# Preparation phase: the evacuation of the transposed layer-norm banks is handed from the Vector engine to the Scalar engine, and the interleaving of the first max pieces with the last preparation pieces is shifted

A Trainium2 kernel in raw Bass, reviewed for correctness before it was run.

## The reference

~~~python
import numpy as np
import jax
import jax.numpy as jnp
def _softmax(x, axis=-1):
    return jax.nn.softmax(x, axis=axis)
def _gelu(x):
    return jax.nn.gelu(x, approximate=True)
def _silu(x):
    return jax.nn.silu(x)
def _sigmoid(x):
    return jax.nn.sigmoid(x)
def _layernorm(x, axis=-1, eps=1e-05):
    m = jnp.mean(x, axis=axis, keepdims=True)
    v = jnp.var(x, axis=axis, keepdims=True)
    return (x - m) / jnp.sqrt(v + eps)
def _scatter_add(tgt, idx, src, axis=0):
    return tgt.at[idx].add(src)
def _segment_sum(src, seg, n):
    return jax.ops.segment_sum(src, seg, n)
kernel_name = 'mk_flamingo_gated_d1_seqx_r4_ca9f71'
def setup_inputs(seed: int=0):
    np.random.seed(seed)
    _w = jnp.asarray
    def _rec_inputs():
        import jax
        import jax.numpy as jnp
        _rk = jax.random.key(seed)
        x = -0.0002928 + 1 * jax.random.normal(jax.random.fold_in(_rk, 1), (4, 512, 256), jnp.float32)
        _lenS = 512 - jax.random.randint(jax.random.fold_in(_rk, 7), (4,), 0, max(1, 512 // 4) + 1, jnp.int32)
        _lenS2 = 1601 - jax.random.randint(jax.random.fold_in(_rk, 8), (4,), 0, max(1, 1601 // 4) + 1, jnp.int32)
        _ctx_512P = jax.random.normal(jax.random.fold_in(_rk, 11), (4, 16, 128), jnp.float32)
        _ctx_512c = jax.random.dirichlet(jax.random.fold_in(_rk, 511), 0.3 * jnp.ones((16,), jnp.float32), (4, 1601))
        _ctx_512t = jnp.einsum('bsk,bkd->bsd', _ctx_512c, _ctx_512P)
        _ctx_512t = _ctx_512t * jax.lax.rsqrt(jnp.mean(jnp.square(_ctx_512t)) + 1e-12) * 0.953939
        ctx_512 = 0.00222621 + 0.99962 * (_ctx_512t + 0.3 * jax.random.normal(jax.random.fold_in(_rk, 611), (4, 1601, 128), jnp.float32))
        _g = jax.random.normal(jax.random.fold_in(_rk, 9001), (2, 1), jnp.float32)
        _g = jnp.sign(_g) * jnp.maximum(jnp.abs(_g), 1.0) + (_g == 0) * 1.0
        g_xattn = _g[0]
        g_ffn = _g[1]
        return (x, ctx_512, g_xattn, g_ffn)
    x, ctx_512, g_xattn, g_ffn = _rec_inputs()
    def _L0_xattn_setup():
        import jax, jax.numpy as jnp
        import numpy as np
        B, T, TC, C, CC, H = (2, 512, 128, 256, 128, 16)
        D = C // H
        def _heads(t):
            b, l, _ = t.shape
            return t.reshape(b, l, H, D).transpose(0, 2, 1, 3)
        key = jax.random.key(seed)
        ks = jax.random.split(key, 18)
        w = lambda k, i, o: jax.random.normal(k, (i, o), jnp.float32) / np.sqrt(i).astype(np.float32)
        return {'x': jax.random.normal(ks[0], (B, T, C), jnp.float32), 'cross_input': jax.random.normal(ks[1], (B, TC, CC), jnp.float32), 'Wk': w(ks[2], C, C), 'bk': jnp.zeros((C,), jnp.float32), 'Wq': w(ks[3], C, C), 'bq': jnp.zeros((C,), jnp.float32), 'Wv': w(ks[4], C, C), 'bv': jnp.zeros((C,), jnp.float32), 'Wck': w(ks[5], CC, C), 'bck': jnp.zeros((C,), jnp.float32), 'Wcq': w(ks[6], C, C), 'bcq': jnp.zeros((C,), jnp.float32), 'Wcv': w(ks[7], CC, C), 'bcv': jnp.zeros((C,), jnp.float32), 'Wp': w(ks[8], C, C), 'bp': jnp.zeros((C,), jnp.float32)}
    _L0_xattn_all = _L0_xattn_setup()
    _L0_xattn_in = {k: v for k, v in _L0_xattn_all.items() if k in ('Wk', 'bk', 'Wq', 'bq', 'Wv', 'bv', 'Wck', 'bck', 'Wcq', 'bcq', 'Wcv', 'bcv', 'Wp', 'bp')}
    del _L0_xattn_all
    def _L0_ffn_setup():
        import jax, jax.numpy as jnp
        import numpy as np
        H, I, E_ROUTED, TOP_K = (256, 704, 7, 2)
        B, S = (4, 512)
        def _expert(h, g, u, d):
            return jnp.einsum('...i,hi->...h', jax.nn.silu(h @ g.T) * (h @ u.T), d)
        key = jax.random.key(seed)
        ks = jax.random.split(key, 10)
        sc = 0.02
        return {'x': jax.random.normal(ks[0], (B, S, H), dtype=jnp.float32), 'sg': jax.random.normal(ks[1], (I, H), dtype=jnp.float32) * sc, 'su': jax.random.normal(ks[2], (I, H), dtype=jnp.float32) * sc, 'sd': jax.random.normal(ks[3], (H, I), dtype=jnp.float32) * sc, 'rg': jax.random.normal(ks[4], (E_ROUTED, I, H), dtype=jnp.float32) * sc, 'ru': jax.random.normal(ks[5], (E_ROUTED, I, H), dtype=jnp.float32) * sc, 'rd': jax.random.normal(ks[6], (E_ROUTED, H, I), dtype=jnp.float32) * sc, 'wr': jax.random.normal(ks[7], (E_ROUTED, H), dtype=jnp.float32) * sc, 'rb': jnp.zeros((E_ROUTED,), dtype=jnp.float32)}
    _L0_ffn_all = _L0_ffn_setup()
    _L0_ffn_in = {k: v for k, v in _L0_ffn_all.items() if k in ('sg', 'su', 'sd', 'rg', 'ru', 'rd', 'wr', 'rb')}
    del _L0_ffn_all
    return {'x': x, 'ctx_512': ctx_512, 'g_xattn': g_xattn, 'g_ffn': g_ffn, 'L0_xattn_Wk': _L0_xattn_in['Wk'], 'L0_xattn_bk': _L0_xattn_in['bk'], 'L0_xattn_Wq': _L0_xattn_in['Wq'], 'L0_xattn_bq': _L0_xattn_in['bq'], 'L0_xattn_Wv': _L0_xattn_in['Wv'], 'L0_xattn_bv': _L0_xattn_in['bv'], 'L0_xattn_Wck': _L0_xattn_in['Wck'], 'L0_xattn_bck': _L0_xattn_in['bck'], 'L0_xattn_Wcq': _L0_xattn_in['Wcq'], 'L0_xattn_bcq': _L0_xattn_in['bcq'], 'L0_xattn_Wcv': _L0_xattn_in['Wcv'], 'L0_xattn_bcv': _L0_xattn_in['bcv'], 'L0_xattn_Wp': _L0_xattn_in['Wp'], 'L0_xattn_bp': _L0_xattn_in['bp'], 'L0_ffn_sg': _L0_ffn_in['sg'], 'L0_ffn_su': _L0_ffn_in['su'], 'L0_ffn_sd': _L0_ffn_in['sd'], 'L0_ffn_rg': _L0_ffn_in['rg'], 'L0_ffn_ru': _L0_ffn_in['ru'], 'L0_ffn_rd': _L0_ffn_in['rd'], 'L0_ffn_wr': _L0_ffn_in['wr'], 'L0_ffn_rb': _L0_ffn_in['rb']}
def reference(x, ctx_512, g_xattn, g_ffn, L0_xattn_Wk, L0_xattn_bk, L0_xattn_Wq, L0_xattn_bq, L0_xattn_Wv, L0_xattn_bv, L0_xattn_Wck, L0_xattn_bck, L0_xattn_Wcq, L0_xattn_bcq, L0_xattn_Wcv, L0_xattn_bcv, L0_xattn_Wp, L0_xattn_bp, L0_ffn_sg, L0_ffn_su, L0_ffn_sd, L0_ffn_rg, L0_ffn_ru, L0_ffn_rd, L0_ffn_wr, L0_ffn_rb):
    import jax
    import jax.numpy as jnp
    def _L0_xattn_ref(x, cross_input, Wk, bk, Wq, bq, Wv, bv, Wck, bck, Wcq, bcq, Wcv, bcv, Wp, bp):
        import jax, jax.numpy as jnp
        import numpy as np
        B, T, TC, C, CC, H = (2, 512, 128, 256, 128, 16)
        D = C // H
        def _heads(t):
            b, l, _ = t.shape
            return t.reshape(b, l, H, D).transpose(0, 2, 1, 3)
        scale = np.float32(1.0 / np.sqrt(D))
        q = _heads(x @ Wq + bq)
        k = _heads(x @ Wk + bk)
        v = _heads(x @ Wv + bv)
        att = jnp.einsum('bhqd,bhkd->bhqk', q, k) * scale
        causal = jnp.tril(jnp.ones((T, T), bool))
        att = jnp.where(causal[None, None], att, -jnp.inf)
        y = jnp.einsum('bhqk,bhkd->bhqd', jax.nn.softmax(att, axis=-1), v)
        qc = _heads(x @ Wcq + bcq)
        kc = _heads(cross_input @ Wck + bck)
        vc = _heads(cross_input @ Wcv + bcv)
        attc = jnp.einsum('bhqd,bhkd->bhqk', qc, kc) * scale
        y = y + jnp.einsum('bhqk,bhkd->bhqd', jax.nn.softmax(attc, axis=-1), vc)
        y = y.transpose(0, 2, 1, 3).reshape(x.shape[0], T, C)
        return y @ Wp + bp
    def _L0_ffn_ref(x, sg, su, sd, rg, ru, rd, wr, rb):
        import jax, jax.numpy as jnp
        import numpy as np
        H, I, E_ROUTED, TOP_K = (256, 704, 7, 2)
        B, S = (4, 512)
        def _expert(h, g, u, d):
            return jnp.einsum('...i,hi->...h', jax.nn.silu(h @ g.T) * (h @ u.T), d)
        shared_out = _expert(x, sg, su, sd)
        logits = x @ wr.T + rb
        probs = jax.nn.softmax(logits, axis=-1)
        scores, idx = jax.lax.top_k(probs, TOP_K)
        scores = scores / scores.sum(axis=-1, keepdims=True)
        w = jnp.sum(scores[..., None] * jax.nn.one_hot(idx, E_ROUTED, dtype=x.dtype), axis=-2)
        out = shared_out
        for e in range(E_ROUTED):
            out = out + w[..., e:e + 1] * _expert(x, rg[e], ru[e], rd[e])
        return out
    x = x + jnp.tanh(g_xattn[0]) * _L0_xattn_ref(_layernorm(x, axis=-1), ctx_512, L0_xattn_Wk, L0_xattn_bk, L0_xattn_Wq, L0_xattn_bq, L0_xattn_Wv, L0_xattn_bv, L0_xattn_Wck, L0_xattn_bck, L0_xattn_Wcq, L0_xattn_bcq, L0_xattn_Wcv, L0_xattn_bcv, L0_xattn_Wp, L0_xattn_bp)
    x = x + jnp.tanh(g_ffn[0]) * _L0_ffn_ref(_layernorm(x, axis=-1), L0_ffn_sg, L0_ffn_su, L0_ffn_sd, L0_ffn_rg, L0_ffn_ru, L0_ffn_rd, L0_ffn_wr, L0_ffn_rb)
    return x
_drawn_inputs = setup_inputs
def setup_inputs(seed=0):
    import zlib
    import numpy as np
    out = dict(_drawn_inputs(seed))
    spreads = {'L0_xattn_bk': (0.0, 2.0),
     'L0_xattn_bq': (0.0, 0.757),
     'L0_xattn_bv': (0.0, 0.1),
     'L0_xattn_bck': (0.0, 2.0),
     'L0_xattn_bcq': (0.0, 0.513),
     'L0_xattn_bcv': (0.0, 0.1),
     'L0_xattn_bp': (0.0, 0.1),
     'L0_ffn_rb': (0.0, 0.8)}
    factors = {'L0_ffn_rg': 3.334,
     'L0_ffn_ru': 3.29,
     'L0_ffn_rd': 3.293,
     'L0_ffn_wr': 4.006,
     'L0_ffn_sg': 2.79}
    for name, (base, spread) in spreads.items():
        noise = np.random.default_rng([zlib.crc32(name.encode()), seed]).standard_normal(out[name].shape)
        drawn = base * np.exp(spread * noise) if base else spread * noise
        out[name] = jnp.asarray(drawn.astype(out[name].dtype))
    for name, factor in factors.items():
        out[name] = (out[name] * factor).astype(out[name].dtype)
    return out
~~~

## The kernel before

This version passed the check below.

Parts that the change does not touch are left out, as marked.

~~~python
from contextlib import ExitStack
import numpy as np
import concourse.bass as bass
from concourse import mybir
F32 = mybir.dt.float32
BF16 = mybir.dt.bfloat16
U32 = mybir.dt.uint32
ACT = mybir.ActivationFunctionType
ALU = mybir.AluOpType
AX_X = mybir.AxisListType.X
P = 128
B, T, C = 4, 512, 256
TC, CC = 1601, 128
H, D = 16, 16
NB = 4
NS = NB + 2
NU = B * H
TT = T // P
NT = B * TT
CT = -(-TC // P)
CTAIL = TC - (CT - 1) * P
VT = TT + CT
NE, I = 7, 704
TOP = 2
E8 = NE + 1
CUTS = [(i, min(P, I - i)) for i in range(0, I, P)]
IT = len(CUTS)
WHOLE, REST = divmod(I, P)
SHARED_CUTS = [(i, min(P, I - i)) for i in range(0, I, P)]
assert len(SHARED_CUTS) == IT == WHOLE + 1 and 2 * REST == P
WE = 4 * I + IT * C
NTOK = B * T
NSLOT = (NTOK * TOP + NE * (P - 1)) // P
SHARED = NE
ROUTE_WIDTHS = [P, P, P, NT, E8 * E8, NSLOT, NSLOT + 1, NT, 1]
ROUTE_COLS = sum(ROUTE_WIDTHS)
ROUTE_AT = [(sum(ROUTE_WIDTHS[:i]), sum(ROUTE_WIDTHS[:i + 1])) for i in range(len(ROUTE_WIDTHS))]
SCALE = float(D) ** -0.5
EPS = 1e-5
LOW = -1e30
KROWS = 6 * D
MROWS = 2
VW = 32
CHUNK = 512
NCH = TC // CHUNK
TAIL = TC - NCH * CHUNK
CROSS_PIECES = [("cross", qt, j) for qt in range(TT) for j in range(NCH)]
MAX_PIECES = (CROSS_PIECES[0:1] + [("tail",), ("left", 1)] + CROSS_PIECES[1:4] + [("diag",)] + CROSS_PIECES[4:11]
              + [("left", 3)] + CROSS_PIECES[11:])
NMAX = len(MAX_PIECES)
NDVE = NMAX - 1
DIAG = MAX_PIECES.index(("diag",))
LEFT = {1: [(1, 0), (2, P)], 3: [(3, 0)]}
X, Y = True, False
GROUPS = [[(X, 0, 0), (X, 1, 512)], [(X, 2, 0), (Y, 0, 512)], [(X, 3, 0), (X, 4, 512)], [(X, 5, 0), (Y, 1, 512)],
          [(X, 6, 0), (X, 7, 512)], [(X, 8, 0), (X, 12, 512)], [(X, 9, 0), (X, 10, 512)],
          [(X, 11, 0), (Y, 2, 512), (Y, 3, 768)]]
BUFFER = [0, 1, 2, 3, 4, 5, 2, 3]
BUF_AT = [2048, 3072, 0, 1024, 4096, 5120]
BUF_END = 6144
NG = len(GROUPS)
PHASES = [[(X, 0), (X, 1), (X, 2), (Y, 0)], [(X, 3), (X, 4), (X, 5), (Y, 1)],
          [(X, 6), (X, 7), (X, 8), (X, 12)], [(X, 9), (X, 10), (X, 11), (Y, 2), (Y, 3)]]
NPH = len(PHASES)
EXPS_BY = [2, 4, 6, NG]
MASKS_BY = [1, 2, 2, TT]
MASKED = [(0, 1), (1, 3), (2, 7), (3, 7)]
WHERE = {(c, kt): BUF_AT[BUFFER[g]] + c0 for g, grp in enumerate(GROUPS) for c, kt, c0 in grp}
NR = 4
VR = 2
NQ = 5
CROSS, SELF, REST_SUMS = (0, 1, 2), 3, 4
CPAD = CT * P
KSIZE, QSIZE = (T + CPAD) // 2, T
BACK = 2
DONE = NMAX - BACK
MAXED = NMAX + DONE
NREDUCED = NU * NDVE - (MAXED - 2)
LN_SUMS_AT, LN_STD_AT, LN_ROWS_AT = [15, 20, 20, 20], [10, 15, 15, 15], [8, 11, 11, 11]
def numbered(order):
    out, maxes, scores = [], 0, 0
    for word in order.split():
        if word == "max":
            out.append(("max", maxes))
            maxes += 1
        elif word == "score":
# ... lines 87 to 90 left out
        else:
            out.append((word,))
    assert maxes == NMAX and scores == NG
    return out
PE_ORDER = numbered("max score max score max values3 "
                    "max score max score rows max max max values0 "
                    "max max score max score max max values1 "
                    "spare max score max score max rest values2")
FIRST_SCORES = [item for item in PE_ORDER if item[0] == "score" and item[1] < 2]
FIRST_ORDER = FIRST_SCORES + [item for item in PE_ORDER if item not in FIRST_SCORES]
ENTRIES = [item for item in PE_ORDER if item[0] in ("max", "spare", "rest")]
RING = 3
assert len(ENTRIES) % RING == 0
XN_BANK = [0, 1, 4, 5, 6, 7, 4, 5]
GH = P // D
NGRP = NU // GH
BEGUN = GH - 2
TURNS = NGRP - 1
DENS_IN, RECIP_IN, SUMS_IN, OUT_IN, RECIP_AT = 3, 4, 6, 7, 6
assert GH % NR == 0 and BEGUN >= 2
def group_of(u):
    done = u - BEGUN
    return divmod(done, GH) if 0 <= done < GH * TURNS else (None, None)
def run_steps(step):
    for u in range(NU):
        step(u, u % NR, u > 0, u + 1 < NU, u + 2 < NU, *group_of(u))
FIRST_AHEAD = 16
AHEAD = 10
WARM = 28
TURN_AHEAD = 4
PREP_CHUNKS = [(0, 401), (401, 801), (801, 1201), (1201, 1601)]
def width(cross, kt):
    return T if cross else T - kt * P
def program(nc, a):
    ctx = ExitStack()
    with ctx:
        def sb(name, shape, dt=F32):
            return ctx.enter_context(nc.sbuf_tensor(name, shape, dt))
        def sem(name):
            return ctx.enter_context(nc.semaphore(name))
        q_parts = nc.dram_tensor("q_parts", (NU, D, 3, 2 * T), BF16, kind="Internal").ap()
        k_parts = nc.dram_tensor("k_parts", (NU, D, 3, T + TC), BF16, kind="Internal").ap()
        o_parts = nc.dram_tensor("o_parts", (NU, NQ * VW, T), F32, kind="Internal").ap()
        recip_rows = nc.dram_tensor("recip_rows", (NGRP, 2, GH, T), F32, kind="Internal").ap()
        xn_rows = nc.dram_tensor("xn_rows", (NTOK, C), F32, kind="Internal").ap()
        ps = ctx.enter_context(nc.psum_tensor("ps", [P, 7, 512], F32))
        ps7 = ctx.enter_context(nc.psum_tensor("ps7", [P, 512], F32))
        x = sb("x", [P, NT, C])
        xnT = sb("xnT", [P, B, 2, T])
        yT = xnT[:, :, :, :].rearrange("p b k t -> p (b k) t")
        shared = sb("shared", [P, NT * C])
        xn = shared[:, :].rearrange("p (t c) -> p t c", t=NT)
        parts = [("values", NU * VT * D), ("big", B * TC), ("kst", (NR - 1) * KSIZE), ("qst", (NR - 1) * QSIZE),
                 ("vst", VR * VT * VW), ("wq", 6 * C), ("wck", C), ("wv", 2 * C), ("wcv", C), ("res", NB * 512)]
        place, end = {}, 0
        for part, n in parts:
            place[part] = (end, end + n)
            end += n
        arena = sb("arena", [P, max(end, (NE + 1) * WE)])
        def region(part):
            return arena[:, place[part][0]:place[part][1]]
# ... lines 152 to 194 left out
        DW = T // D
# ... lines 196 to 247 left out
        LEAD = NT // 2
        running = lanes[:, 4 * P:4 * P + 2 * (LEAD + NT) * E8].rearrange("p (b t e) -> p b t e", b=2, t=LEAD + NT)
        table = rt(NSLOT)
        empty = rt(NSLOT)
        result_at = rt(NSLOT)
        weights = arena[:, 0:(NE + 1) * WE].rearrange("p (e w) -> p e w", e=NE + 1)
        wgus = weights[:, SHARED, 0:4 * I].rearrange("p (k i) -> p k i", k=2)
        wds = weights[:, SHARED, 4 * I:WE].rearrange("p (i c) -> p i c", i=IT)
        LENT = 3
        hT = [h.rearrange("p (i t) -> p i t", i=IT) for h in (
            arena[:, LENT * WE:LENT * WE + IT * T], shared[:, 0:IT * T], work[:, :], shared[:, 0:IT * T])]
        HT_TILES = IT * T // C
        xg = wp
        yt = bv
        QUARTER, PIECE = P // 4, C // 4
        back = bv[:, 2, 0:NSLOT]
        row_at = bv[:, 2, NSLOT:2 * NSLOT].bitcast(U32)
        xgT = work[:, 0:4 * P].rearrange("p (b k t) -> p b k t", b=2, k=2)
        hidT = work[:, 4 * P:4 * P + 2 * WHOLE * P].rearrange("p (b i t) -> p b i t", b=2, i=WHOLE)
        hid_rest = work[:, WHOLE * T:WHOLE * T + 2 * P].rearrange("p (b t) -> p b t", b=2)
        gu_of = weights[:, :, 0:4 * I].rearrange("p e (j k i) -> p e j k i", j=2, k=2)
        HALF = WHOLE - 1
        gu = weights[:, SHARED, 0:4 * HALF * P].rearrange("p (j k i) -> p j k i", j=2, k=2)
        gu_last = weights[:, SHARED, 4 * HALF * P:4 * I].rearrange("p (k i) -> p k i", k=2)
        names = ("loaded first_load bias_load early late masks_load x_first seq1 seq2 seq3 setup_done ln_done std_ready sqrt_done prep_mm prep_freed hi_done mid_done "
                 "split_done scr0 scr1 scr2 scr3 scr4 scr5 stack0 stack1 stack2 stack3 v_ready qk_done exp_done pv_done max_mm max_red diag_in diag_masked diag_max mx_clear mcols_clear "
                 "m_all m_hi m_split rows_tr rows_evac rows_ready masked o_evac o_even o_odd rest_evac rest_even rest_odd parts_free den_in num_in den_half den_sum den_third num_half num_third num_sum recip_done recip_out recip_in y_cross y_self y_done dve_chain "
                 "pool_chain proj_mm xn_turned xn_freed x2_ready tanh_done bias_gated x_biased wr_ready logits_mm logits_out logits_turned gap_ready exp2_done "
                 "first_rows rows_out took_ready counts_mm counts_out lane_ready table_mm table_out "
                 "shared_load routed_load route_load up_mm silu_done h_done rest_zeros down_mm acc_done gathered0 gathered1 xT_ready "
                 "copied up2_mm silu2_done h2_done down2_mm y_ready scattered based routed rows_ready2").split()
        S = {n: sem(n) for n in names}
        scr = [S[f"scr{i}"] for i in range(NS)]
        stack = [S[f"stack{i}"] for i in range(NR)]
        sequence = [S["x_first"], S["seq1"], S["seq2"], S["seq3"]]
        gathered = [S["gathered0"], S["gathered1"]]
        o_written = [S["o_even"], S["o_odd"]]
        rest_written = [S["rest_even"], S["rest_odd"]]
        block = ctx.enter_context(nc.Block())
        def bank_of(*item):
            return (ps[:, 4, :], ps[:, 5, :], ps7[:, :])[ENTRIES.index(item) % RING]
        rows_bank = ps[:, 6, 0:P]
        NPROJ = 6
        def proj_bank(t):
            if t >= 2 * NPROJ:
                return (ps[:, 4, 0:C], ps[:, 5, 0:C], ps[:, 6, 0:C], ps7[:, 0:C])[t % TT]
            return (ps[:, 4, 0:C], ps[:, 5, 0:C], ps7[:, 0:C], ps[:, 2, 0:C], ps[:, 3, 0:C], ps[:, 6, 0:C])[t % NPROJ]
        def xn_bank(n):
            return ps7[:, :] if XN_BANK[n] == 7 else ps[:, XN_BANK[n], :]
# ... lines 297 to 325 left out
        for b in range(1, B):
            later_loads.append((*sequences(b, b + 1), sequence[b]))
            for c0, c1 in ((b * TC, b * TC + TC // 2), (b * TC + TC // 2, (b + 1) * TC)):
                later_loads.append((ctxT[:, c0:c1], a["ctxT"][:, c0:c1], sequence[b]))
            if b == 1:
                later_loads += [(*load, S["masks_load"]) for load in mask_loads]
            if b == B - 2:
                later_loads += [(*load, S["late"]) for load in late_loads]
        FIRST_LOADS, BIASES, EARLY, LOADED, MASKS, LATE = [16 * len(l) for l in (
            first_loads, bias_loads, early_loads, weight_loads, mask_loads, late_loads)]
        def mixed(some, others):
            return [p for _, p in sorted([((i + 0.5) / len(l), p) for l in (some, others) for i, p in enumerate(l)])]
        contexts = [mixed([("split", b, 3, hf, c0, c1) for hf in range(2) for c0, c1 in PREP_CHUNKS],
                          [("value", b, t) for t in range(TT, VT)]) for b in range(B)]
        own = [mixed([("split", b, t, hf, 0, T) for t in range(3) for hf in range(2)],
                     [("value", b, t) for t in range(TT)]) for b in range(B)]
        turns = [[("turn", b, k) for k in range(2)] for b in range(B)]
        sections = [contexts[0][:FIRST_AHEAD] + turns[0] + contexts[0][FIRST_AHEAD:FIRST_AHEAD + TURN_AHEAD]]
        for b in range(B):
            rest = contexts[b][FIRST_AHEAD + TURN_AHEAD if b == 0 else AHEAD:] + (contexts[b + 1][:AHEAD] if b < B - 1 else [])
            section = mixed(rest, own[b])
            if b < B - 1:
                section = section[:-TURN_AHEAD] + turns[b + 1] + section[-TURN_AHEAD:]
            sections.append(section)
        pieces = sections[0] + sections[1] + sections[2] + mixed(
            sections[3] + sections[4], [("max", c // NMAX, c % NMAX) for c in range(MAXED)])
        split_of = {}
        for n, p in enumerate(pieces):
            if p[0] == "split":
                split_of[n] = len(split_of)
        NSPLIT = len(split_of)
        NPREP = 7
        def prep_bank(n):
            return ps[:, (n - len(pieces)) % NPREP, :]
        def prep_clear(eng, bank):
            eng.wait_ge(S["prep_freed"], len(pieces) - NPREP + bank + 1)
        SWITCH = min(s for n, s in split_of.items() if n >= len(sections[0]) + len(sections[1]))
        LOAD_AFTER = [*range(5), *range(6, 6 + 2 * (len(later_loads) - 8), 2)]
        LOAD_AFTER += [max(SWITCH, LOAD_AFTER[-1]) + 6 + 2 * i for i in range(3)]
        def cut_slot(s):
            if s % NS < NB:
                return cut[:, s % NS, :, :]
            at = (0 if s >= SWITCH else B - 1) * TC + (s % NS - NB) * (3 * T // 2)
            return ctxT[:, at:at + 3 * T // 2].bitcast(BF16).rearrange("p (i t) -> p i t", i=3)
        def res_slot(s):
            if s % NS < NB:
                return res[:, s % NS, :]
            b = 0 if s >= SWITCH else B - 1
            return xnT[:, b, s % NS - NB, :]
        def uses(k, before):
            return len(range(k, before, NS))
        FIRST = 1 + max(s for n, s in split_of.items() if pieces[n][1] == 0)
        begin = [min(n for n, p in enumerate(pieces) if p[0] != "max" and p[1] == b) for b in range(B)]
        turn_end = {b: 1 + max(n for n, p in enumerate(pieces) if p[:2] == ("turn", b)) for b in range(B)}
        turn_at = [turn_end[b] - 2 for b in range(B)]
        ROWS_AT = pieces.index(("max", 0, NMAX - 1)) + 8
        REST_OF_FIRST = min(n for n, p in enumerate(pieces) if p[0] == "split" and p[4] >= first_cols
                            or p[0] == "value" and p[2] >= TT and (p[2] - TT + 1) * P > first_cols)
        SETUP = turn_end[1]
        BIAS_AT = []
# ... lines 386 to 396 left out
        def _(sp):
            for dst, src in first_loads:
                sp.dma_start(dst, src).then_inc(S["first_load"], 16)
            for dst, src in bias_loads:
                sp.dma_start(dst, src).then_inc(S["bias_load"], 16)
            for dst, src in early_loads:
                sp.dma_start(dst, src).then_inc(S["early"], 16)
            dst, src = sequences(0, 1)
            sp.dma_start(dst, src).then_inc(S["x_first"], 16)
            for dst, src in weight_loads:
                sp.dma_start(dst, src).then_inc(S["loaded"], 16)
            RUNS = ((0, 48), (48, 80), (80, 96))
            def stack_load(u, r, run, q):
# ... lines 410 to 423 left out
            for n, p in enumerate(pieces):
# ... lines 425 to 429 left out
                if i == 0:
                    for k in range(NS):
                        sp.wait_ge(scr[k], 16 * uses(k, FIRST))
                    sp.wait_ge(S["pool_chain"], 3 * NR)
                    sp.wait_ge(S["setup_done"], 1)
                if 0 <= i < len(first_stacks):
                    stack_load(*first_stacks[i])
                sp.wait_ge(S["split_done"], s + 1)
                sp.dma_start(scratch(b, t, hf, c0, c1), cut_slot(s)[:, :, 0:c1 - c0]).then_inc(scr[s % NS], 16)
                if s == LOAD_AFTER[-3]:
                    for k in range(NB, NS):
                        sp.wait_ge(scr[k], 16 * uses(k, SWITCH))
                if s in LOAD_AFTER:
                    dst, src, landed = later_loads[LOAD_AFTER.index(s)]
# ... lines 444 to 517 left out
            for b in range(B):
                sp.wait_ge(S["ln_done"], NT + TT * (b + 1))
                sp.dma_start(xn_rows[b * T:(b + 1) * T].rearrange("(t p) c -> p t c", p=P),
                             xn[:, b * TT:(b + 1) * TT, :]).then_inc(S["first_rows" if b < B - 1 else "rows_out"], 16)
# ... lines 522 to 544 left out
        def _(pe):
# ... lines 546 to 586 left out
            def max_piece(u, r, c):
                bank_free(u, "max", c)
                v, piece, slot = (u + 1, c + DONE, r + 1) if c < BACK else (u + 2, c - BACK, r + 2)
                max_product(v, slot % NR, piece, bank_of("max", c)).then_inc(S["max_mm"], 1)
            def max_rows(v, out):
                pe.wait_ge(S["m_split"], v + 1)
# ... lines 593 to 595 left out
            for _ in range(WARM):
                pe.matmul(ps7[:, 0:P], mcols[:, :], mcols[:, :], start=True, stop=True)
            pe.wait_ge(S["first_load"], FIRST_LOADS)
            for n, p in enumerate(pieces):
                bk = prep_bank(n)
                if n >= NPREP:
                    pe.wait_ge(S["prep_freed"], n - NPREP + 1)
                b = p[1]
                if n == REST_OF_FIRST:
                    pe.wait_ge(S["early"], EARLY)
                if n == ROWS_AT:
                    max_rows(0, ps7[:, 0:P])
                if b > 0 and n == begin[b]:
                    pe.wait_ge(sequence[b], 48)
                if p[0] == "max":
                    _, v, c = p
                    if v == 0 and c == 0:
                        pe.wait_ge(S["pool_chain"], 3 * NR)
                        pe.wait_ge(S["setup_done"], 1)
                    if c == 0:
                        pe.wait_ge(stack[v], 96)
                    mm = max_product(v, v, c, bk)
                elif p[0] == "turn":
                    if p[2] == 0:
                        pe.wait_ge(S["loaded"], LOADED)
                        pe.wait_ge(S["ln_done"], TT * (b + 1))
                    mm = layer_turn(bk, b, p[2])
                elif p[0] == "split":
                    _, _, t, hf, c0, c1 = p
                    if t < 3:
                        pe.wait_ge(S["prep_freed"], turn_end[b])
                        for k in range(2):
                            mm = pe.matmul(bk, wq[:, t, k, hf * P:(hf + 1) * P], xnT[:, b, k, :],
# ... lines 629 to 632 left out
                else:
# ... lines 634 to 638 left out
                    else:
                        k0 = (t - TT) * P
                        kn = min(P, TC - k0)
                        mm = pe.matmul(bk[0:kn, 0:C], ctxT[:, b * TC + k0:b * TC + k0 + kn], wcv[:, :],
                                       start=True, stop=True)
                mm.then_inc(S["prep_mm"], 1)
            def score(u, r, g, i):
                cross, kt, c0 = GROUPS[g][i]
# ... lines 647 to 727 left out
            def turn_logits():
# ... lines 729 to 731 left out
                mm.then_inc(S["logits_turned"], 1)
            pe.wait_ge(S["late"], LATE)
            pe.wait_ge(S["max_red"], NREDUCED)
            pe.wait_ge(S["rows_evac"], NU)
# ... lines 736 to 748 left out
            def turn_xn(b):
                pe.wait_ge(S["ln_done"], NT + TT * (b + 1))
                if b > 0:
                    pe.wait_ge(S["x2_ready"], NT)
# ... lines 753 to 824 left out
            def expert_of(i):
                return pe.value_load(tile_expert[0:1, bass.ds(i, 1)], min_val=0, max_val=NE - 1)
            def turn(i, b):
                up_main(i, b, 0)
                e = expert_of(i - 1)
# ... lines 830 to 885 left out
        def _(act):
            def deviations(k, b0, b1):
                act.wait_ge(S["std_ready"], k)
                act.activation(sd[:, b0 * TT:b1 * TT], sd[:, b0 * TT:b1 * TT], ACT.Sqrt).then_inc(S["sqrt_done"], 1)
            def first_part(n):
                _, b, t, hf, c0, c1 = pieces[n]
                s = split_of[n]
                act.wait_ge(S["prep_mm"], n + 1)
                if s >= NS:
                    act.wait_ge(scr[s % NS], 16 * (s // NS))
                act.activation(cut_slot(s)[:, place_of(t)[0], 0:c1 - c0], prep_bank(n)[:, 0:c1 - c0], ACT.Identity,
                               bias=bqk[:, t, hf:hf + 1]).then_inc(S["hi_done"], 1)
            def second_part(n):
                _, b, t, hf, c0, c1 = pieces[n]
                s = split_of[n]
                act.wait_ge(S["prep_freed"], n + 1)
                act.activation(cut_slot(s)[:, place_of(t)[1], 0:c1 - c0], res_slot(s)[:, 0:c1 - c0], ACT.Copy
                               ).then_inc(S["mid_done"], 1)
            def rows_out(v, out):
                act.wait_ge(S["rows_tr"], v + 1)
                if v:
                    act.wait_ge(S["rows_ready"], v * 16)
                act.activation(rowst[:, :], out[0:MROWS * 2 * TT, 0:P], ACT.Copy).then_inc(S["rows_evac"], 1)
            def rows_load(v, r):
                act.wait_ge(S["rows_evac"], v + 1)
                act.dma_start(qst[r][KROWS:KROWS + MROWS, :, :].rearrange("p i t -> p (i t)"), rowst[:, :]
                              ).then_inc(S["rows_ready"], 16)
            act.wait_ge(S["mcols_clear"], 1)
            act.activation(warm[:, :], mcols[:, 0:1], ACT.Sqrt)
            act.wait_ge(S["bias_load"], BIASES)
            splits = sorted(split_of)
            first_part(splits[0])
            for n, n_next in zip(splits, splits[1:]):
                first_part(n_next)
                second_part(n)
                if n < ROWS_AT <= n_next:
                    rows_out(0, ps7)
                    rows_load(0, 0)
                for b in range(B):
                    if n < turn_at[b] - LN_STD_AT[b] <= n_next:
                        deviations(1 + b, b, b + 1)
                        if b == B - 1:
                            act.activation(warm[:, :], gates[:, 0:1], ACT.Exp)
                if n < SETUP + 7 <= n_next:
                    act.wait_ge(S["masks_load"], MASKS)
                    act.activation(tg[:, :], gates[:, :], ACT.Tanh).then_inc(S["tanh_done"], 1)
            second_part(splits[-1])
            def diag_out(u):
                act.wait_ge(S["max_mm"], u * NMAX + (BACK + DIAG + 1))
                act.wait_ge(S["diag_max"], u + 2)
                act.activation(router[:, 0:T], bank_of("max", BACK + DIAG), ACT.Copy).then_inc(S["diag_in"], 1)
            def rest_out(u):
                act.wait_ge(S["pv_done"], u * NPH + 3)
                if u >= 2:
                    act.wait_ge(rest_written[u % 2], 16 * (u // 2))
                act.activation(restsb[u % 2][P - VW:P, :], bank_of("rest")[P - VW:P, :], ACT.Copy).then_inc(S["rest_evac"], 1)
            def sums_out(u):
                v = u - 1
                act.wait_ge(S["pv_done"], u * NPH)
                if v >= 2:
                    act.wait_ge(o_written[v % 2], 16 * (v // 2))
                act.activation(osb[v % 2], ps[:, 6, :], ACT.Copy).then_inc(S["o_evac"], 1)
            def step(u, r, prev, nxt, nxt2, group=None, h=None):
                for g in range(NG):
# ... lines 950 to 981 left out
            def xn_out(b):
                for n in (2 * b, 2 * b + 1):
                    act.wait_ge(S["xn_turned"], n + 1)
                    act.activation(xnT[:, b, n % 2, :], xn_bank(n), ACT.Copy).then_inc(S["xn_freed"], 1)
            def shared_silu(tb, it0=0, it1=IT):
                for it, (i0, m) in [*enumerate(SHARED_CUTS)][it0:it1]:
# ... lines 988 to 1011 left out
            act.wait_ge(S["logits_mm"], 1)
            act.activation(logit_rows, ps7[:, :], ACT.Copy).then_inc(S["logits_out"], 1)
            shared_silu(1, 2, IT)
            act.wait_ge(S["gap_ready"], 1)
# ... lines 1016 to 1022 left out
            act.activation(table, ps7[:, 0:NSLOT], ACT.Copy)
            act.activation(slot_weight[:, :], ps7[:, NSLOT:2 * NSLOT], ACT.Copy).then_inc(S["table_out"], 1)
            def expert_of(i):
                return act.value_load(tile_expert[0:1, bass.ds(i, 1)], min_val=0, max_val=NE - 1)
            def copy_main(e, j):
                act.activation(gu[:, j:j + 1, :, :], gu_of[:, bass.ds(e, 1), j, :, 0:HALF * P], ACT.Copy).then_inc(S["copied"], 1)
            def copy_last(e):
                w = HALF * P
                act.activation(gu_last[:, :, 0:P + REST].unsqueeze(1), gu_of[:, bass.ds(e, 1), 0, :, w:I], ACT.Copy)
                act.activation(gu_last[:, :, P + REST:2 * P].unsqueeze(1), gu_of[:, bass.ds(e, 1), 1, :, w + P:I], ACT.Copy)
                act.activation(gu_last[:, :, 2 * P:3 * P].unsqueeze(1), gu_of[:, bass.ds(e, 1), 1, :, w:w + P], ACT.Copy
                               ).then_inc(S["copied"], 1)
            def turn(i, b, ahead=True):
                if ahead:
                    e = expert_of(i + 1)
# ... lines 1038 to 1059 left out
        def _(pool):
# ... lines 1061 to 1084 left out
            for n, p in enumerate(pieces):
# ... lines 1086 to 1090 left out
                if s:
                    pool.wait_ge(S["split_done"], s)
                for v in range(2):
                    if n_before < pieces.index(("max", v, DIAG)) + 7 <= n:
                        diag_mask(v)
                n_before = n
                pool.wait_ge(S["mid_done"], s + 1)
                pool.tensor_tensor(cut_slot(s)[:, place_of(t)[2], 0:w], res_slot(s)[:, 0:w],
                                   cut_slot(s)[:, place_of(t)[1], 0:w], ALU.subtract).then_inc(S["split_done"], 1)
                if n in BIAS_AT:
                    tile = BIAS_AT.index(n)
                    pool.wait_ge(S["bias_gated"], 1)
                    pool.wait_ge(S["ln_done"], (tile // TT + 1) * TT)
                    pool.wait_ge(S["split_done"], s + 1)
                    pool.tensor_tensor(x[:, tile, :], x[:, tile, :], bv[:, 2, :], ALU.add).then_inc(S["x_biased"], 1)
                    pool.wait_ge(S["x_biased"], tile + 1)
# ... lines 1107 to 1127 left out
            def outputs(j):
# ... lines 1129 to 1135 left out
                pool.wait_ge(S["y_done"], j + 1)
                pool.nop(nofuse=True).then_inc(S["parts_free"], 1)
            def mask(u, n0, n1):
                for n in range(n0, n1):
# ... lines 1140 to 1161 left out
            for v in range(2):
                if n_before < pieces.index(("max", v, DIAG)) + 7:
                    diag_mask(v)
            pool.wait_ge(S["prep_freed"], len(pieces))
            value_copy(0, 0)
            pool.wait_ge(S["v_ready"], 1)
            fill_rows(NR - 1, 3 * NR)
            pool.nop(nofuse=True).then_inc(S["parts_free"], 1)
            run_steps(step)
            den_sums(NGRP - 1)
# ... lines 1172 to 1205 left out
        def _(dve):
# ... lines 1207 to 1215 left out
            def variances(t0, t1):
                for t in range(t0, t1 - 1):
                    dve.bn_aggr(mv[:, t, :], st[:, t, :])
                link(dve.bn_aggr(mv[:, t1 - 1, :], st[:, t1 - 1, :]))
                dve.tensor_scalar(sd[:, t0:t1], mv[:, t0:t1, 1], EPS, None, ALU.add).then_inc(S["std_ready"], 1)
            def scale_rows(t):
                dve.tensor_scalar(xn[:, t, :], x[:, t, :], mv[:, t, 0:1], rs[:, t:t + 1],
                                  ALU.subtract, ALU.mult).then_inc(S["ln_done"], 1)
            def reduce_bank(v, c, out):
                piece = MAX_PIECES[c]
# ... lines 1226 to 1235 left out
            def reduce_piece(u, c):
                dve.wait_ge(S["max_mm"], u * NMAX + (c + 1))
                v, piece = (u + 1, c + DONE) if c < BACK else (u + 2, c - BACK)
                reduce_bank(v, piece, bank_of("max", c)).then_inc(S["max_red"], 1)
            def diag_reduce(v):
                dve.wait_ge(S["diag_masked"], v + 1)
                if v:
                    dve.wait_ge(S["m_all"], v)
                dve.tensor_reduce(mx[:, 0, :, 2], diag, AX_X, ALU.max).then_inc(S["diag_max"], 1)
            def max_parts(v, i):
                if i == 0:
                    if v:
                        dve.wait_ge(S["max_red"], (v + 1) * NDVE - (MAXED - 2))
                        dve.wait_ge(S["m_split"], v)
                    dve.wait_ge(S["diag_max"], v + 1)
                    dve.tensor_reduce(mneg[:, :, :], mx[:, :, :, :], AX_X, ALU.max).then_inc(S["m_all"], 1)
                if i == 1:
                    dve.wait_ge(S["m_all"], v + 1)
                    dve.tensor_scalar(mparts[:, 0, :, :], mneg[:, :, :], -1.0, None, ALU.mult).then_inc(S["m_hi"], 1)
                if i == 2:
                    dve.wait_ge(S["m_hi"], v + 1)
                    dve.scalar_tensor_tensor(out=mparts[:, 1, :, :], in0=mneg[:, :, :], scalar=-1.0,
                                             in1=mparts[:, 0, :, :], op0=ALU.mult, op1=ALU.subtract
                                             ).then_inc(S["m_split"], 1)
            dve.wait_ge(S["bias_load"], BIASES)
            dve.wait_ge(S["pool_chain"], 1)
            dve.wait_ge(S["mcols_clear"], 1)
            dve.wait_ge(S["mx_clear"], 1)
            for n, p in enumerate(pieces):
                bk = prep_bank(n)
                b = p[1]
                for later in range(B):
# ... lines 1268 to 1274 left out
                    if ahead == LN_ROWS_AT[later]:
                        dve.wait_ge(S["sqrt_done"], 1 + later)
                        link(dve.reciprocal(rs[:, t0:t0 + TT], sd[:, t0:t0 + TT]))
                    if 0 <= LN_ROWS_AT[later] - ahead < TT:
                        scale_rows(t0 + LN_ROWS_AT[later] - ahead)
                if n == SETUP:
                    dve.wait_ge(S["loaded"], LOADED)
                    dve.wait_ge(S["masks_load"], MASKS)
                    dve.tensor_copy(identb[:, :], ident[:, :]).then_inc(S["setup_done"], 1)
                if n == SETUP + 12:
                    dve.wait_ge(S["tanh_done"], 1)
                    dve.tensor_scalar(bv[:, 2, :], bv[:, 2, :], tg[:, 0:1], None, ALU.mult).then_inc(S["bias_gated"], 1)
                dve.wait_ge(S["prep_mm"], n + 1)
                if p[0] == "max":
                    _, v, c = p
                    if (v, c) == (0, NMAX - 1):
                        diag_reduce(0)
                    if c == DIAG:
                        if v:
                            dve.wait_ge(S["diag_max"], v)
                        dve.tensor_copy(router[:, 0:T], bk).then_inc(S["diag_in"], 1)
                        dve.wait_ge(S["diag_in"], v + 1)
                        dve.nop().then_inc(S["prep_freed"], 1)
                    else:
                        reduce_bank(v, c, bk).then_inc(S["prep_freed"], 1)
                    if (v, c) == (0, NMAX - 1):
                        dve.wait_ge(S["prep_freed"], n + 1)
                        for i in range(3):
                            max_parts(0, i)
                elif p[0] == "turn":
                    if b == B - 1:
                        dve.wait_ge(S["split_done"], SWITCH)
                    dve.tensor_copy(xnT[:, b, p[2], :], bk).then_inc(S["prep_freed"], 1)
                elif p[0] == "split":
                    _, _, t, hf, c0, c1 = p
                    s = split_of[n]
                    dve.wait_ge(S["hi_done"], s + 1)
                    if s >= NS:
                        dve.wait_ge(S["split_done"], s - NS + 1)
                    dve.scalar_tensor_tensor(out=res_slot(s)[:, 0:c1 - c0], in0=bk[:, 0:c1 - c0],
                                             scalar=bqk[:, t, hf:hf + 1], in1=cut_slot(s)[:, place_of(t)[0], 0:c1 - c0],
                                             op0=ALU.add, op1=ALU.subtract).then_inc(S["prep_freed"], 1)
                else:
                    t = p[2]
                    kn = CTAIL if t == VT - 1 else P
                    dve.tensor_tensor(v_all[0:kn, b * H:(b + 1) * H, t, :],
                                      bk[0:kn, 0:C].rearrange("p (h d) -> p h d", h=H),
                                      bv[0:kn, 0 if t < TT else 1, :].rearrange("p (h d) -> p h d", h=H),
                                      ALU.add).then_inc(S["prep_freed"], 1)
            def reciprocals(j):
                dve.wait_ge(S["den_sum"], j + 1)
                dve.reciprocal(recip[:, :, :], den[:, 2:4, :]).then_inc(S["recip_done"], 1)
            def step(u, r, prev, nxt, nxt2, group=None, h=None):
                for c in range(NMAX):
                    if c == 0 and nxt:
                        diag_reduce(u + 1)
                    if c != BACK + DIAG and (nxt if c < BACK else nxt2):
# ... lines 1332 to 1338 left out
            def shared_hidden(tb, it0=0, it1=IT):
                for it, (i0, m) in [*enumerate(SHARED_CUTS)][it0:it1]:
# ... lines 1341 to 1344 left out
                    dve.tensor_tensor(h, h, up, ALU.mult).then_inc(S["h_done"], 1)
            dve.wait_ge(S["late"], LATE)
            link(dve.memset(wr_cols[:, :, :], 0.0))
            dve.tensor_copy(wr_cols[:, :, 0:NE], wr[:, :, :]).then_inc(S["wr_ready"], 1)
# ... lines 1349 to 1356 left out
            def tail_scale(t):
                if t % TT == 0:
                    dve.wait_ge(S["sqrt_done"], 1 + B + t // TT)
                    link(dve.reciprocal(rs[:, t:t + TT], sd[:, t:t + TT]))
                scale_rows(t)
# ... lines 1362 to 1394 left out
            link(dve.memset(lg[:, :, NE:E8], -3e38))
            dve.wait_ge(S["late"], LATE)
            dve.wait_ge(S["logits_turned"], 1)
            for b in range(B):
# ... lines 1399 to 1512 left out
            def result(i, b, first):
# ... lines 1514 to 1516 left out
                dve.tensor_scalar(yt[:, b, :], result_bank(b), slot_weight[:, bass.ds(i, 1)], None, ALU.mult
                                  ).then_inc(S["y_ready"], 1)
            def turn(i, b, first):
                rows_turned(i + 1, 1 - b)
                hidden(i, b)
# ... lines 1522 to 1550 left out
def kernel(**inputs):
# ... lines 1552 to 1592 left out
    aps = {k: nc.dram_tensor("in_" + k, v.shape, F32, kind="ExternalInput").ap() for k, v in arrays.items()}
    aps["out"] = nc.dram_tensor("out", (NTOK + P, C), F32, kind="ExternalOutput").ap()
# ... lines 1595 to 1598 left out
~~~

## The change

The two transposed layer-norm banks of each batch are now copied from PSUM into `xnT` by ScalarE, which takes load off VectorE in the preparation loop. VectorE keeps its role as the only engine that counts `prep_freed`: it waits for the new semaphore `turn_out` and then frees the bank with a nop. The row-max pieces of the first two units now start four pieces later (`MAX_AHEAD = 4`) and are spread over the remaining fifty pieces, so that the last two sections get under way before the max work joins them.

~~~diff
--- before.py
+++ after.py
@@ -115,8 +115,9 @@
     for u in range(NU):
         step(u, u % NR, u > 0, u + 1 < NU, u + 2 < NU, *group_of(u))
 FIRST_AHEAD = 16
 AHEAD = 10
+MAX_AHEAD = 4
 WARM = 28
 TURN_AHEAD = 4
 PREP_CHUNKS = [(0, 401), (401, 801), (801, 1201), (1201, 1601)]
 def width(cross, kt):
@@ -268,9 +269,9 @@
         gu_of = weights[:, :, 0:4 * I].rearrange("p e (j k i) -> p e j k i", j=2, k=2)
         HALF = WHOLE - 1
         gu = weights[:, SHARED, 0:4 * HALF * P].rearrange("p (j k i) -> p j k i", j=2, k=2)
         gu_last = weights[:, SHARED, 4 * HALF * P:4 * I].rearrange("p (k i) -> p k i", k=2)
-        names = ("loaded first_load bias_load early late masks_load x_first seq1 seq2 seq3 setup_done ln_done std_ready sqrt_done prep_mm prep_freed hi_done mid_done "
+        names = ("turn_out loaded first_load bias_load early late masks_load x_first seq1 seq2 seq3 setup_done ln_done std_ready sqrt_done prep_mm prep_freed hi_done mid_done "
                  "split_done scr0 scr1 scr2 scr3 scr4 scr5 stack0 stack1 stack2 stack3 v_ready qk_done exp_done pv_done max_mm max_red diag_in diag_masked diag_max mx_clear mcols_clear "
                  "m_all m_hi m_split rows_tr rows_evac rows_ready masked o_evac o_even o_odd rest_evac rest_even rest_odd parts_free den_in num_in den_half den_sum den_third num_half num_third num_sum recip_done recip_out recip_in y_cross y_self y_done dve_chain "
                  "pool_chain proj_mm xn_turned xn_freed x2_ready tanh_done bias_gated x_biased wr_ready logits_mm logits_out logits_turned gap_ready exp2_done "
                  "first_rows rows_out took_ready counts_mm counts_out lane_ready table_mm table_out "
@@ -346,10 +347,11 @@
             section = mixed(rest, own[b])
             if b < B - 1:
                 section = section[:-TURN_AHEAD] + turns[b + 1] + section[-TURN_AHEAD:]
             sections.append(section)
-        pieces = sections[0] + sections[1] + sections[2] + mixed(
-            sections[3] + sections[4], [("max", c // NMAX, c % NMAX) for c in range(MAXED)])
+        last = sections[3] + sections[4]
+        pieces = sections[0] + sections[1] + sections[2] + last[:MAX_AHEAD] + mixed(
+            last[MAX_AHEAD:], [("max", c // NMAX, c % NMAX) for c in range(MAXED)])
         split_of = {}
         for n, p in enumerate(pieces):
             if p[0] == "split":
                 split_of[n] = len(split_of)
@@ -912,11 +914,20 @@
                               ).then_inc(S["rows_ready"], 16)
             act.wait_ge(S["mcols_clear"], 1)
             act.activation(warm[:, :], mcols[:, 0:1], ACT.Sqrt)
             act.wait_ge(S["bias_load"], BIASES)
+            def turned_out(n):
+                _, b, k = pieces[n]
+                act.wait_ge(S["prep_mm"], n + 1)
+                if b == B - 1:
+                    act.wait_ge(S["split_done"], SWITCH)
+                act.activation(xnT[:, b, k, :], prep_bank(n), ACT.Copy).then_inc(S["turn_out"], 1)
             splits = sorted(split_of)
             first_part(splits[0])
             for n, n_next in zip(splits, splits[1:]):
+                for m in range(n + 1, n_next):
+                    if pieces[m][0] == "turn":
+                        turned_out(m)
                 first_part(n_next)
                 second_part(n)
                 if n < ROWS_AT <= n_next:
                     rows_out(0, ps7)
@@ -1301,11 +1312,11 @@
                         dve.wait_ge(S["prep_freed"], n + 1)
                         for i in range(3):
                             max_parts(0, i)
                 elif p[0] == "turn":
-                    if b == B - 1:
-                        dve.wait_ge(S["split_done"], SWITCH)
-                    dve.tensor_copy(xnT[:, b, p[2], :], bk).then_inc(S["prep_freed"], 1)
+                    dve.wait_ge(S["turn_out"], 2 * b + p[2] + 1)
+                    dve.wait_ge(S["prep_freed"], n)
+                    dve.nop().then_inc(S["prep_freed"], 1)
                 elif p[0] == "split":
                     _, _, t, hf, c0, c1 = p
                     s = split_of[n]
                     dve.wait_ge(S["hi_done"], s + 1)
~~~

## The check

The check is the build for the chip, then a run in the instruction-level simulator with its race detector on. The run must end, and the outputs must be finite and agree with the reference within bounds. The ways it can end:

A. it passes
B. a data race: two accesses to the same memory (SBUF, PSUM or DRAM) that nothing orders, a PSUM bank conflict among them
C. a semaphore race: a wait that different increments can meet, or an increment or clear that is not ordered with a wait and can change what the wait sees
D. deadlock or hang: instructions wait on each other for ever, whether the build finds the cycle, the simulator stops, or the run times out
E. NaN or inf turns up in an output or on the way
F. wrong values: finite, but they differ from the reference by more than the check allows
G. a read of memory that was never written or still holds another tile's data, or an access out of bounds
H. the build refuses the kernel: no space, an operand or instruction that the hardware rules do not allow, or a check of the builder such as low-precision accumulation
I. the chip stops the program with an error

## The review, before the run

**PSUM bank of a turn piece.** PE writes it, and ACT reads it after `act.wait_ge(S["prep_mm"], n + 1)`. PE reuses the bank at piece n+7 after `prep_freed >= n+1`. That count now comes from the DVE nop, which follows `dve.wait_ge(S["turn_out"], 2 * b + p[2] + 1)`. The chain ACT, `turn_out`, DVE, `prep_freed`, PE is closed.

**Counts.** Turns occur in the order (0,0), (0,1), (1,0) up to (3,1), so `turn_out` reaches 1..8 and matches 2b+k+1. Only ACT increments it. `prep_freed` still gets one increment per piece. A nop could overtake an earlier DVE instruction still in flight, but `dve.wait_ge(S["prep_freed"], n)` stops that.

**Every turn is visited.** ACT scans `range(n + 1, n_next)` between consecutive splits. The first split is piece 1 and the first turns are pieces 16 and 17, between splits 14 and 19. No turn lies before the first split or after the last.

**`xnT` readers and earlier users.**
- PE reads `xnT` for the own splits after `prep_freed >= turn_end[b]`, which includes both nops. In `own[b]` a split comes first, so the values follow that wait in PE order.
- `xnT[:, 3]` serves as `res_slot` for s < SWITCH. ACT waits `split_done >= SWITCH`, which covers Pool's last reads and, through them, the DVE writes.
- `xnT[:, 0]` becomes `res_slot` later. DVE has already passed `turn_out` 1 and 2 by then, and its `prep_mm` wait puts the write after PE's reads.

**Deadlock, the place of least trust.** `turned_out(m)` now precedes `first_part(n_next)` and `second_part(n)`. Its `prep_mm` wait is weaker than the wait `first_part(n_next)` already had. If it came after `first_part`, a long gap could lock up, so the last batch needs numbers.

Counted from the start of `last`, the splits run ..., 32, 35, 38, then turns at 41 and 43 with max (0,14) between them, then splits 48, 49, 52, 54.
- `turned_out(43)` needs PE at 43, hence `prep_freed >= 37`. The splits up to 35 have had `first_part`.
- `first_part(48)` needs pieces up to 41 freed. Piece 41 is a turn whose ACT copy was issued just before.
- Split SWITCH-1 lies two sections back, so its `second_part` is long done.

**Shifted max pieces.**
- Max (0,6) is at 21. Pool masks at the first split at or beyond 28, which is 32.
- Max (0,15) is at 45, so DVE finds `diag_masked` reachable.
- `ROWS_AT` is 53. ACT takes it between splits 52 and 54, after DVE's `max_parts` at 45.
- Max (1,6) is at 63, and split 73 carries its mask.
- The stacks are needed later than before, which is the safe direction.

**Layer norm of batch 3.** `turn_at[3]` is 42, so sums start at 22, std is at 27 and rows run 31–34. ACT takes `deviations` between splits 25 and 27, the same pair of splits as before. Split order and `SWITCH` do not change, and `LOAD_AFTER` depends only on split numbers.

**Ties in `mixed`.** Equal positions compare "max" against "split" or "value", so the sort is well defined.

**Types and resources.** The copy is fp32, [128,512] from one bank to `xnT[:, b, k, :]`. `Copy` is already used this way, and the Trainium skill's ScalarE page says it sits in every table set. About 114 semaphores are in use, against the 256 on the core, of which some are reserved.

**Residual doubts.** The `BIAS_AT` code is left out. Twelve splits remain after the last turn, so it should have room. `dve.nop()` without `nofuse` follows the existing diagonal path, though two turn nops in a row are new.

Chances: A 0.89, B 0.03, C 0.02, D 0.04, E 0.003, F 0.007, G 0.003, H 0.005, I 0.002.

Forecast: A

## The result

The version passed the check. It also gave the right result on a Trainium2 chip.

## An earlier try

An earlier version of this change failed with a semaphore race:

~~~text
SemaphoreRace: DVE (I-17765) increments semaphore 116:prep_freed from 16 to 17 and is not ordered after PE (I-1258)'s wait for it >= 13, which can be met by DVE (I-17755) (incremented it to 13) and also by this update: on hardware the wait may pass after either.
~~~

From that version to this one:

~~~diff
--- before.py
+++ after.py
@@ -1308,18 +1308,19 @@
                         dve.nop().then_inc(S["prep_freed"], 1)
                     else:
                         reduce_bank(v, c, bk).then_inc(S["prep_freed"], 1)
                     if (v, c) == (0, NMAX - 1):
                         dve.wait_ge(S["prep_freed"], n + 1)
                         for i in range(3):
                             max_parts(0, i)
                 elif p[0] == "turn":
                     dve.wait_ge(S["turn_out"], 2 * b + p[2] + 1)
+                    dve.wait_ge(S["prep_freed"], n)
                     dve.nop().then_inc(S["prep_freed"], 1)
                 elif p[0] == "split":
                     _, _, t, hf, c0, c1 = p
                     s = split_of[n]
                     dve.wait_ge(S["hi_done"], s + 1)
                     if s >= NS:
                         dve.wait_ge(S["split_done"], s - NS + 1)
                     dve.scalar_tensor_tensor(out=res_slot(s)[:, 0:c1 - c0], in0=bk[:, 0:c1 - c0],
                                              scalar=bqk[:, t, hf:hf + 1], in1=cut_slot(s)[:, place_of(t)[0], 0:c1 - c0],
~~~

## Which parts matter

Each of these was run through the same check:

- the change without its part at lines 1305 to 1307 (from `if b == B - 1:`) of the kernel before: failed with a data race ("PsumBankConflict: PSUM bank conflict (core 0): Activation READ(ps) and the earlier DVE READ(ps) both use PSUM bank 1, partitions 0-31, and nothing orders them: the earlier instruction is DVE instruction #31 and engine Activation is only synchronized with DVE instructions through #26. Two engines may not access one 2048-byte PSUM bank within the same 32-partition quadrant at the same time, reads included and whether or not their bytes overlap (here partitions 0-127 on DVE and 0-127 on Activation): the bank is one single-ported RAM per partition and the ha")

## Why

**Counting `prep_freed`.** VectorE used to free a turn's bank with the increment on its own `tensor_copy`, which completes behind the earlier VectorE work. It now frees the bank with `dve.nop().then_inc(S["prep_freed"], 1)`. The Trainium skill's PSUM page says that a nop runs on the sequencer, which waits only until earlier instructions are dispatched, so its increment can fire before they complete.

The earlier try shows this exactly, and the printed lists reproduce its numbers:
- `contexts[0]` puts splits at pieces 1, 3, 6, 9, 11, 14 and 19. The first turns are pieces 16 and 17, so the increment from 16 to 17 is the nop of piece 16.
- The nop waits for ScalarE's `turn_out`. Before `turned_out(16)`, ScalarE ran `second_part(11)`, which waits for `prep_freed >= 12`. Twelve increments were therefore proven, and the 13th to 16th were not.
- PE's wait for 13 belongs to piece 19, since `n - NPREP + 1` is 13 there. The nop could stand in for a missing increment and let PE overwrite a bank still being read.

`dve.wait_ge(S["prep_freed"], n)` closes the gap: all n earlier increments must have landed before the nop adds its own. It cannot block for ever, because those n increments come from VectorE instructions earlier in the same program. That line is the only difference between the failed try and the passing version.

**One reader per bank.** With lines 1305 to 1307 left as before, VectorE still copies the turn's bank while ScalarE copies it too. That run failed with a bank conflict between the two reads in bank 1. There are 162 pieces, and `(16 - 162) % 7` is 1, which fits the first turn. In the passing version only ScalarE reads the bank for a turn piece, and PE reuses it through `turn_out` and then `prep_freed`.

**Readers of `xnT`.** `turn_out` counts 1 to 8 and matches `2 * b + p[2] + 1`. PE's `pe.wait_ge(S["prep_freed"], turn_end[b])` includes both nops of the batch, so the projections see ScalarE's finished copies.

**Reuse of `xnT[:, B - 1]`.** Until SWITCH this memory holds residual slots that Pool reads. The guard `act.wait_ge(S["split_done"], SWITCH)` moved to ScalarE together with the write. Leaving it on VectorE would have left ScalarE's write unordered by it; not run.

**Placement on ScalarE.** `turned_out(m)` stands before `first_part(n_next)`. Counted from the start of `last`, the final turns are at 41 and 43, and the splits around them are at 38 and 48. PE cannot issue piece 48 until piece 41 is freed. Had `first_part` of 48 come first in ScalarE's order, ScalarE would wait for PE at 48, PE for VectorE's nop at 41, and that nop for `turned_out` of 41, later in ScalarE's order. That is a deadlock by reading; not run.

**Shifted max pieces.** `ROWS_AT` and the mask points come from `pieces.index`, so they move with the list. In the same numbering, max (0, 6) is at 21, Pool's mask comes at split 32, and VectorE needs the mask at 45.

**Not settled.** No run isolates `MAX_AHEAD` or the SWITCH guard. The `BIAS_AT` code is left out above. Nothing shown says whether the change is faster.

## On a chip

The race message itself says what matters on the chip: "on hardware the wait may pass after either". This version gave the right result on a Trainium2 chip, but one right run does not by itself exclude a rare ordering; beyond that result, the orderings argued here rest on the code.

## The review in hindsight

The review was right. The deciding step was "A nop could overtake an earlier DVE instruction still in flight, but `dve.wait_ge(S["prep_freed"], n)` stops that." The earlier try lacked just that line and failed with the semaphore race it prevents.

Its first point, the chain from ScalarE through `turn_out`, VectorE and `prep_freed` to PE, is what the run with VectorE's copy kept breaks: with two readers of one bank and nothing between them, the check reported a bank conflict.

The deadlock analysis used the right numbers: turns at 41 and 43, the next split at 48, and a turn copy issued before that split's `first_part`. It named this as the place of least trust. The passing run shows that this placement does not lock up; no run tried the other one. The evidence shows the nop's count to be a place where an earlier version did fail. The review closed that place with the correct line, so the ranking did no harm.

## What to carry to other kernels

When work moves to another engine and the old engine keeps the counter by means of a nop, make the nop wait both for the new engine's signal and for the counter's own previous value. Of the counter's earlier increments, the new engine's signal proves only those that engine had already waited for, directly or through another engine's signal, so count which ones it covers. Remove the old engine's access in the same change, or order it, because two engines reading the same quadrant of one PSUM bank at the same time conflict even when neither writes.
